# A change to a kernel

A Trainium2 kernel in raw Bass. Each change is traced through the code before it is run; then its result is given, and at the end why.

## The inputs

From the reference program:

~~~python
kernel_name = 'mk_xattn_ffn_d2_seqx_r8_9f516b'
~~~

The reference program's inputs, by name, type and shape:

~~~text
x: float32 [128, 64, 128]
ctx_1024: float32 [128, 64, 128]
L0_ffn_w1: float32 [512, 128]
L0_ffn_conv_w: float32 [512, 1, 3]
L0_ffn_conv_b: float32 [512]
L0_ffn_w2: float32 [128, 512]
L1_ffn_w1: float32 [512, 128]
L1_ffn_w2: float32 [128, 512]
~~~

## The kernel

This version passes the check below. Parts that the changes do not touch are left out, as marked.

~~~python
import concourse.bass as bass
from concourse import mybir
from contextlib import ExitStack
import numpy as np
F32 = mybir.dt.float32
F16 = mybir.dt.float16
ALU = mybir.AluOpType
ACT = mybir.ActivationFunctionType
AX = mybir.AxisListType
P = 128
NB, SEQ, D = 128, 64, 128
HID = 512
HEADS, HD = 16, 8
TILES = NB * SEQ // P
G = 4
NG = TILES // G
SPG = G * P // SEQ
CH = HID // P
SLOT = 32
VW = 2 * (2 * HD + 1)
AVN = 96
EPS = 1e-5
MAGIC = 1.5 * 2 ** 23
HALF_MAGIC = 1.5 * 2 ** 10
C_CREDIT = 1
HBANK = (1, 2, 6, 7)
BACK_LAG = {"B": 3, "D": 3}
LEAD = 2
CBUF = 4
# ... lines 30 to 43 stand in the diff
    es = ExitStack()
    def sb(name, shape, dt=F32):
        return es.enter_context(nc.sbuf_tensor(name, shape, dt))
    def sem(name):
        return es.enter_context(nc.semaphore(name))
    xg = x.rearrange("b s d -> (b s) d").rearrange("(t p) d -> p t d", p=P)
    cg = ctx_.rearrange("b s d -> (b s) d").rearrange("(t p) d -> p t d", p=P)
    og = out.rearrange("b s d -> (b s) d").rearrange("(t p) d -> p t d", p=P)
    with es:
        X = sb("X", [P, TILES, D])
        tables = sb("tables", [P, 5, D])
        cosq, sinq, cosk, sink, ident = (tables[:, n, :] for n in range(5))
        pad16 = sb("pad16", [P, 2 * HEADS * SLOT + D], F16)
        qpad, kpad = pad16[:, 0:HEADS * SLOT], pad16[:, HEADS * SLOT:2 * HEADS * SLOT]
        ident16 = pad16[:, 2 * HEADS * SLOT:]
        wall = sb("wall", [P, 4, HID])
        tern = sb("tern", [P, 4, HID], F16)
        wsum = sb("wsum", [P, 4])
        wscale = sb("wscale", [P, 4])
        wrec = sb("wrec", [P, 4])
        ones = sb("ones", [P, P])
        ones33 = sb("ones33", [33, P], F16)
        cw = sb("cw", [P, CH, 3])
        cwhl = sb("cwhl", [P, 2, CH, 3])
        cwh16 = sb("cwh16", [P, CH, 3], F16)
        cb = sb("cb", [1, HID])
        cbs = sb("cbs", [1, HID])
        cbl = sb("cbl", [1, HID], F16)
        bias33 = sb("bias33", [33, HID], F16)
        wk = sb("wk", [P, 2, 3, CH, D], F16)
        convT = sb("convT", [P, 2, 3, HID], F16)
        wT = sb("wT", [P, 3, HID], F16)
# ... lines 76 to 82 left out
        spare2 = sb("spare2", [P, 1])
        mhalf = sb("mhalf", [P, G])
        n = sb("n", [P, 2, G, D])
        ctxb = sb("ctxb", [P, CBUF, G, D])
# ... lines 87 to 95 left out
        vT = sb("vT", [P, 2, 3, 2, SPG, SEQ], F16)
# ... lines 97 to 105 left out
        rb = sb("rb", [P, G, D])
        qr = sb("qr", [P, G, D])
        kr = sb("kr", [P, G, D])
        qp = sb("qp", [P, 2, G, HEADS, SLOT], F16)
        kp = sb("kp", [P, 2, G, HEADS, SLOT], F16)
        vx = sb("vx", [P, 2, G, HEADS // 2 * VW + AVN - VW])
        qT4 = sb("qT4", [P, 2, 4, P], F16)
        kbd = sb("kbd", [P, G, 4, 2, 4, SEQ], F16)
        q2T = sb("q2T", [P, 2, 4, P], F16)
        pT = sb("pT", [P, 2, 2 * HID])
        nm = sb("nm", [P, 2, HEADS])
        rden = sb("rden", [P, HEADS // 2, 2])
        O = sb("O", [P, 2, G, D])
# ... lines 119 to 129 stand in the diff
        rstd_ready = {s: sem(f"rstd_ready_{s}") for s in stages}
        n_ready = {s: sem(f"n_ready_{s}") for s in stages}
# ... lines 132 to 141 stand in the diff
        f = {}
        for s in "BD":
            f[s] = {k: sem(f"{k}_{s}") for k in
                    ("q_chain", "v_hi", "front", "front_tr", "front_T", "hid", "hid_act", "h_chain", "h_scale", "h_q",
# ... lines 146 to 152 stand in the diff
        c_rden, c_o, c_mh, c_vx = sem("c_rden"), sem("c_o"), sem("c_mh"), sem("c_vx")
        block = es.enter_context(nc.Block())
        def xs(i):
            return X[:, bass.ds(i * G, G), :]
        def xt_(i, t):
            return X[:, bass.ds(i * G + t, 1), :].rearrange("p a d -> p (a d)")
        def nth(i, c):
            return (i - c) // CBUF + 1
        def later(i, t, d):
# ... lines 162 to 190 stand in the diff
                sp.dma_start(og[:, bass.ds(i * G, G), :], xs(i)).then_inc(out_sem, 16)
            sp.wait_ge(out_sem, 16 * NG)
        @block.vector
# ... lines 194 to 252 stand in the diff
                v.wait_ge(ln_chain[s], 2 * i + 1)
                V.tensor_copy(spare[:, :], stats[:, 0, 0:1])
                for t in range(G):
                    o = V.bn_aggr(mv[:, t, :], stats[:, t, :])
                o.then_inc(ln_chain[s], 1)
                v.wait_ge(ln_chain[s], 2 * i + 2)
                V.tensor_scalar(nmean[:, :], mv[:, :, 0], -1.0, None, ALU.mult)
                V.tensor_scalar(veps[:, :], mv[:, :, 1], EPS, None, ALU.add).then_inc(var_ready[s], 1)
            def a_evac(i):
                v.wait_ge(a_ntr, i + 1)
                wait(v, a_x1, i)
                V.tensor_copy(nT[:, :, :], ps[:, 0, :].rearrange("p (t q) -> p t q", t=G)).then_inc(a_nT, 1)
            def a_body(i, c):
                if there(i + 2):
                    ln_stats("A", i + 2)
                if there(i - 1):
                    v.wait_ge(a_o, i)
                    V.tensor_tensor(xs(i - 1), xs(i - 1), ps[:, 3, :].rearrange("p (t d) -> p t d", t=G), ALU.add).then_inc(x_done["A"], 1)
                if there(i):
                    v.wait_ge(a_g, i + 1)
                    for b in range(2):
                        r = slice(SEQ * b, SEQ * (b + 1))
                        o = V.tensor_tensor(hbd[r, :, SEQ * b:SEQ * (b + 1)], ps[r, 2, 0:G * SEQ].rearrange("p (t q) -> p t q", t=G),
                                            g1[r, :, :], ALU.mult)
# ... lines 277 to 284 stand in the diff
                m1 = 0 if s == "B" else 2
                qc = 5 if s == "B" else 3
                def in_abs(i, p):
                    v.wait_ge(n_ready[s], i + 1)
                    V.tensor_reduce(nabs[:, :], n[:, p, :, :], AX.X, ALU.max, apply_absolute_value=True).then_inc(w["q_chain"], 1)
                def scale_in(i, p):
                    v.wait_ge(w["q_chain"], qc * i + 1)
                    V.tensor_scalar(nabs[:, :], nabs[:, :], 1e-5, 1.0 / 127.0, ALU.max, ALU.mult).then_inc(w["q_chain"], 1)
                    v.wait_ge(w["q_chain"], qc * i + 2)
                    V.reciprocal(qs[:, :], nabs[:, :]).then_inc(w["q_chain"], 1)
                    if s == "D":
                        V.tensor_scalar(rsc[:, p, :], nabs[:, :], wscale[:, m1:m1 + 1], None, ALU.mult).then_inc(w["in_scale"], 1)
# ... lines 297 to 310 left out
                def hid_max(i, t):
                    T = 4 * i + t
                    v.wait_ge(w["hid_act"], T + 1)
                    V.tensor_reduce(habs[:, t:t + 1], h[:, t, :], AX.X, ALU.max, apply_absolute_value=True).then_inc(w["h_chain"], 1)
                def hid_scale(i, t):
                    T = 4 * i + t
                    v.wait_ge(w["h_chain"], 2 * T + 1)
                    V.tensor_scalar(hinv[:, t:t + 1], habs[:, t:t + 1], 1e-5, 1.0 / 127.0, ALU.max, ALU.mult).then_inc(w["h_chain"], 1)
                    v.wait_ge(w["h_chain"], 2 * T + 2)
                    V.reciprocal(hs[:, t:t + 1], hinv[:, t:t + 1]).then_inc(w["h_scale"], 1)
                def add_out(i, p):
# ... lines 322 to 325 left out
                    o.then_inc(x_done[s], 1)
                def body(i, c):
                    p = c % 2
                    if there(i - 2):
                        add_out(i - 2, p)
                    if there(i + 1):
                        in_abs(i + 1, 1 - p)
                        scale_in(i + 1, 1 - p)
                        quant_in(i + 1, 1 - p)
                    if there(i):
                        hid_max(i, 0)
                        hid_scale(i, 0)
                    if there(i):
                        hid_max(i, 1)
                        hid_scale(i, 1)
                    if there(i + 2):
                        ln_stats(s, i + 2)
                    if there(i):
                        hid_max(i, 2)
                        hid_scale(i, 2)
# ... lines 346 to 358 stand in the diff
                    for g_ in range(3):
                        rows = slice(SLOT * g_, SLOT * (g_ + 1))
                        o = V.tensor_copy(kbd[rows, u, :, :, g_, :].rearrange("p r b j -> p (r b) j"),
                                          bank16(4)[rows, 0:HID].rearrange("p (u j) -> p u j", j=SEQ))
                    o.then_inc(c_kT, 1)
                def maxima(T, p, t):
                    v.wait_ge(c_s1, T + 1)
                    V.tensor_reduce(nm[:, t % 2, :], ps[:, 0:2, :].rearrange("p a (u j) -> p (a u) j", j=SEQ),
                                    AX.X, ALU.max, negate=True).then_inc(c_max, 1)
                    v.wait_ge(c_max, T + 1)
                    V.tensor_copy(qp[:, p, t, :, 28], nm[:, t % 2, :]).then_inc(c_mh, 1)
                    v.wait_ge(c_mh, T + 1)
                    V.tensor_tensor(qp[:, p, t, :, 29], nm[:, t % 2, :], qp[:, p, t, :, 28], ALU.subtract).then_inc(c_m, 1)
                def normalise(T, p, t, i):
                    v.wait_ge(c_av, T + 1)
                    av = ps[:, 6, 0:HEADS // 2 * VW].rearrange("p (h b w) -> p h b w", h=HEADS // 2, b=2)
                    V.reciprocal(rden[:, :, :], av[:, :, :, 2 * HD]).then_inc(c_rden, 1)
                    if t == 0:
                        wait(v, x_done["C"], C_CREDIT + (i - 1))
                    v.wait_ge(c_rden, T + 1)
                    for b in range(2):
                        for hp in range(2):
                            src = slice(SEQ * hp, SEQ * (hp + 1))
                            o = V.tensor_tensor(
                                O[SEQ * b:SEQ * (b + 1), p, t, :].rearrange("p (h w d) -> p h w d", w=2, d=HD)[:, :, hp, :],
                                av[src, :, b, HD * hp:HD * (hp + 1)],
                                rden[src, :, b:b + 1].broadcast_to([SEQ, HEADS // 2, HD]), ALU.mult)
                    o.then_inc(c_o, 1)
                def body(i, c):
                    p = c % 2
                    for t in range(G):
                        T = G * i + t
                        if there(i - 1):
                            normalise(T - 4, 1 - p, t, i - 1)
                        g1_, t1 = later(i, t, 1)
                        if there(g1_):
                            evac_k(T + 1, t1)
                        if t == 0 and there(i + 2):
# ... lines 397 to 408 stand in the diff
            def power(s, i):
                g.wait_ge(var_ready[s], i + 1)
                POOL.tensor_tensor(rstd[:, :], veps[:, :], mhalf[:, :], ALU.pow).then_inc(rstd_ready[s], 1)
                g.wait_ge(rstd_ready[s], 2 * i + 1)
                POOL.tensor_tensor(nbias[:, :], nmean[:, :], rstd[:, :], ALU.mult).then_inc(rstd_ready[s], 1)
            def a_body(i, c):
                if there(i + 2):
                    power("A", i + 2)
            def ffn(s):
                w = f[s]
                lag = BACK_LAG[s]
                m2 = 1 if s == "B" else 3
                def low(i):
                    g.wait_ge(w["v_hi"], i + 1)
                    POOL.tensor_tensor(vhl[:, 1, :, :], vq[:, :, :], vhl[:, 0, :, :], ALU.subtract).then_inc(w["front"], 1)
                def quant_in(i, p):
                    g.wait_ge(w["in_scale"], i + 1)
                    wait(g, w["front_tr"], i)
                    POOL.tensor_tensor(spare2[:, :], qs[:, 0:1], qs[:, 0:1], ALU.mult)
                    for t in range(G):
                        o = POOL.tensor_scalar(vhl[:, 0, t, :], n[:, p, t, :], qs[:, t:t + 1], HALF_MAGIC, ALU.mult, ALU.add)
                    o.then_inc(w["front"], 1)
                def quant(i, t, p):
                    T = 4 * i + t
                    g.wait_ge(w["h_scale"], T + 1)
                    wait(g, w["h_tr"], T - 3)
                    POOL.tensor_tensor(hr[:, G * p + t:G * p + t + 1], hinv[:, t:t + 1], wscale[:, m2:m2 + 1], ALU.mult)
                    POOL.tensor_scalar(hq[:, t, :], h[:, t, :], hs[:, t:t + 1], HALF_MAGIC, ALU.mult, ALU.add).then_inc(w["h_q"], 1)
                def body(i, c):
                    p = c % 2
                    if there(i + 1):
                        if s == "B":
                            low(i + 1)
                        else:
                            quant_in(i + 1, 1 - p)
                    if there(i):
                        quant(i, 0, p)
                    if there(i):
                        quant(i, 1, p)
                    if there(i + 2):
                        power(s, i + 2)
# ... lines 450 to 456 stand in the diff
                        return a.unsqueeze(1).broadcast_to([P, G, D])
                    POOL.tensor_tensor(ra[:, :, :], src, table(cos), ALU.mult)
                    for w in range(2):
                        for t in range(G):
                            s_ = src[:, t, :].rearrange("p (h w d) -> p h w d", w=2, d=HD // 2)[:, :, 1 - w, :]
                            t_ = sin.rearrange("p (h w d) -> p h w d", w=2, d=HD // 2)[:, :, w, :]
                            d_ = rb[:, t, :].rearrange("p (h w d) -> p h w d", w=2, d=HD // 2)[:, :, w, :]
                            o = POOL.tensor_tensor(d_, s_, t_, ALU.mult)
                    o.then_inc(c_rope, 1)
                def rope_q(i, p):
                    g.wait_ge(n_ready["C"], i + 1)
                    rope(i, n[:, p, :, :], cosq, sinq)
                    g.wait_ge(c_rope, 2 * i + 2)
                    wait(g, c_lo, 2 * i)
                    POOL.tensor_tensor(qr[:, :, :], ra[:, :, :], rb[:, :, :], ALU.add).then_inc(c_qr, 1)
                    g.wait_ge(c_qr, i + 1)
                def rope_k(i, c):
                    g.wait_ge(c_ctx[c], 16 * nth(i, c))
                    rope(i, ctxb[:, c, :, :], cosk, sink)
                    g.wait_ge(c_rope, 2 * i + 1)
                    wait(g, c_lo, 2 * i - 1)
                    POOL.tensor_tensor(kr[:, :, :], ra[:, :, :], rb[:, :, :], ALU.add).then_inc(c_kr, 1)
                    g.wait_ge(c_kr, i + 1)
                g.sem_inc(x_done["C"], C_CREDIT)
                def add(i, p):
                    g.wait_ge(c_o, 4 * i + 4)
                    POOL.tensor_tensor(xs(i), xs(i), O[:, p, :, :], ALU.add).then_inc(x_done["C"], 1)
                def low_k(i, p):
                    g.wait_ge(c_hik, i + 1)
                    POOL.tensor_tensor(kp[:, p, :, :, 16:24].rearrange("p t h d -> p (t h) d"), kr[:, :, :].rearrange("p t (h d) -> p (t h) d", d=HD),
                                       kp[:, p, :, :, 0:8].rearrange("p t h d -> p (t h) d"), ALU.subtract).then_inc(c_lo, 1)
                def low_q(i, p):
                    g.wait_ge(c_hiq, i + 1)
                    POOL.tensor_tensor(qp[:, p, :, :, 8:16].rearrange("p t h d -> p (t h) d"), qr[:, :, :].rearrange("p t (h d) -> p (t h) d", d=HD),
                                       qp[:, p, :, :, 0:8].rearrange("p t h d -> p (t h) d"), ALU.subtract).then_inc(c_lo, 1)
                def body(i, c):
                    p = c % 2
                    if there(i + 1):
                        low_k(i + 1, 1 - p)
                    if there(i + 2):
                        power("C", i + 2)
                        rope_k(i + 2, (c + 2) % CBUF)
                    if there(i + 1):
                        low_q(i + 1, 1 - p)
                    if there(i + 2):
# ... lines 502 to 518 stand in the diff
                    o = S.activation(n[:, p, t, :], xt_(i, t), ACT.Identity, bias=nbias[:, t:t + 1], scale=rstd[:, t:t + 1])
                o.then_inc(n_ready[s], 1)
            def a_body(i, c):
                p = c % 2
                if there(i):
                    a.wait_ge(a_x1, i + 1)
                    wait(a, a_h, i)
                    S.activation(g1[:, :, :], ps[:, 2, 0:G * SEQ].rearrange("p (t q) -> p t q", t=G), ACT.Gelu_apprx_tanh).then_inc(a_g, 1)
                if there(i + 1):
                    a.wait_ge(a_ctr, i + 2)
                    S.copy(cT[:, :, :], ps[:, 1, :].rearrange("p (t q) -> p t q", t=G)).then_inc(a_cT, 1)
# ... lines 530 to 532 left out
            def ffn(s):
                w = f[s]
                lag = BACK_LAG[s]
                taps = 3 if s == "B" else 1
                def front(i, p, tap):
                    a.wait_ge(w["front_tr"], i + 1)
                    if s == "B":
                        src = bank16(0).rearrange("p (b q) -> p b q", q=SEQ)
                        dst = vT[:, p, tap, :, :, :].rearrange("p a b q -> p (a b) q")
                        o = S.copy(dst[:, :, max(1 - tap, 0):SEQ + min(1 - tap, 0)],
                                   src[:, :, max(tap - 1, 0):SEQ + min(tap - 1, 0)])
                    else:
                        o = S.activation(qT[:, p, :, :], bank16(0)[:, 0:HID].rearrange("p (t q) -> p t q", t=G), ACT.Copy, bias=-HALF_MAGIC)
                    o.then_inc(w["front_T"], 1)
                def act(i, t, p):
                    T = 4 * i + t
                    a.wait_ge(w["hid"], T + 1)
                    wait(a, w["h_q"], T - 3)
                    if s == "B":
                        S.activation(h[:, t, :], ps[:, HBANK[t], :], ACT.Silu, scale=wscale[:, 0:1]).then_inc(w["hid_act"], 1)
                    else:
                        S.activation(h[:, t, :], ps[:, HBANK[t], :], ACT.Gelu, scale=rsc[:, p, t:t + 1]).then_inc(w["hid_act"], 1)
                def back(T, k):
                    a.wait_ge(w["h_tr"], T + 1)
                    S.activation(hqT[:, k, :, :], bank16(3)[:, k * HID:(k + 1) * HID].rearrange("p (c q) -> p c q", c=CH), ACT.Copy, bias=-HALF_MAGIC).then_inc(w["h_T"], 1)
                def body(i, c):
                    p = c % 2
                    for t in range(G):
                        T = G * i + t
                        if t == 3 and there(i + 1):
                            for tap in range(min(taps, 2)):
                                front(i + 1, 1 - p, tap)
                        if there(i):
                            act(i, t, p)
                        if t == 3 and there(i + 1) and s == "B":
                            front(i + 1, 1 - p, 2)
                        if there(later(i, t, -lag)[0]):
# ... lines 570 to 576 stand in the diff
                    wait(a, c_q2tr, 4 * (i - 1))
                    q3 = qr[:, :, :].rearrange("p t (h d) -> p (t h) d", d=HD)
                    qd = qp[:, p, :, :, :].rearrange("p t h s -> p (t h) s")
                    S.copy(qd[:, :, 0:8], q3)
                    S.copy(qd[:, :, 16:24], q3).then_inc(c_hiq, 1)
                def high_k(i, p):
                    a.wait_ge(c_kr, i + 1)
                    wait(a, c_ktr, 4 * (i - 1))
                    k3 = kr[:, :, :].rearrange("p t (h d) -> p (t h) d", d=HD)
                    kd = kp[:, p, :, :, :].rearrange("p t h s -> p (t h) s")
                    S.copy(kd[:, :, 0:8], k3)
                    S.copy(kd[:, :, 8:16], k3).then_inc(c_hik, 1)
                def values(i, p, c, b):
# ... lines 590 to 598 left out
                    if b == 1:
                        o.then_inc(c_vx, 1)
                def evac_k(T, u):
                    a.wait_ge(c_ktr, T + 1)
                    wait(a, c_s2, T - 3)
                    S.copy(kbd[3 * SLOT:, u, :, :, 3, :].rearrange("p r b j -> p (r b) j"),
                           bank16(4)[3 * SLOT:, 0:HID].rearrange("p (u j) -> p u j", j=SEQ)).then_inc(c_kTa, 1)
                def evac_q(T, k):
                    a.wait_ge(c_qtr, T + 1)
                    wait(a, c_s1, T - 1)
                    S.copy(qT4[:, k, :, :].rearrange("p r q -> p (r q)"), bank16(7)[:, 0:HID]).then_inc(c_qT, 1)
                def evac_q2(T, k):
                    a.wait_ge(c_q2tr, T + 1)
                    wait(a, c_s2, T - 1)
                    S.copy(q2T[:, k, :, :].rearrange("p r q -> p (r q)"), bank16(5)[:, 0:HID]).then_inc(c_q2T, 1)
                def exps(T, k):
# ... lines 615 to 621 stand in the diff
                        T = G * i + t
                        g1_, t1 = later(i, t, 1)
                        if there(g1_):
                            evac_k(T + 1, t1)
                            evac_q(T + 1, t1 % 2)
                        if there(later(i, t, -1)[0]):
                            evac_q2(T - 1, (t - 1) % 2)
                        if there(later(i, t, -2)[0]):
                            exps(T - 2, t % 2)
                        if there(i + 1):
                            if t == 0:
                                high_k(i + 1, 1 - p)
                            if t == 1:
                                high_q(i + 1, 1 - p)
                            if t >= 2:
# ... lines 637 to 669 stand in the diff
                    t_.wait_ge(a_h, i)
                    wait(t_, x_done["A"], i - 1)
                    for t in range(G):
                        o = T_.matmul(ps[:, 3, t * D:(t + 1) * D], hbd[:, t, :], ctxb[:, (c - 1) % CBUF, t, :], start=True, stop=True)
                    o.then_inc(a_o, 1)
                if there(i):
                    t_.wait_ge(a_nT, i + 1)
                    t_.wait_ge(a_cT, i + 1)
                    for t in range(G):
                        for b in range(2):
                            r = slice(SEQ * b, SEQ * (b + 1))
                            o = T_.matmul(ps[r, 2, t * SEQ:(t + 1) * SEQ], cT[:, t, r], nT[:, t, r], start=True, stop=True)
                    o.then_inc(a_x1, 1)
                if there(i + 1):
                    t_.wait_ge(a_ctx[(c + 1) % CBUF], 16 * nth(i + 1, (c + 1) % CBUF))
# ... lines 685 to 687 left out
                    t_.wait_ge(n_ready["A"], i + 2)
# ... lines 689 to 691 left out
            def ffn(s):
# ... lines 693 to 703 left out
                def hidden(i, t, p):
# ... lines 705 to 707 left out
                    if s == "B":
# ... lines 709 to 716 left out
                        T_.matmul(hid, ones33[:, :], bias33[:, :], start=False, stop=True).then_inc(w["hid"], 1)
                    else:
                        if t == 0:
                            t_.wait_ge(w["front_T"], i + 1)
                        T_.matmul(hid, qT[:, p, t, :], wT[:, 1, :], start=True, stop=True).then_inc(w["hid"], 1)
# ... lines 722 to 728 left out
                def mm2(T, t, i, p):
                    k = t % 2
                    t_.wait_ge(w["h_T"], T + 1)
                    if t == 0:
                        wait(t_, x_done[s], i - 1)
# ... lines 734 to 738 left out
                def body(i, c):
                    p = c % 2
                    for t in range(G):
                        T = G * i + t
                        if there(i):
                            hidden(i, t, p)
                        g3, t3 = later(i, t, -lag - 1)
                        if there(g3):
                            mm2(T - lag - 1, t3, g3, p if t > lag else 1 - p)
                        g2, t2 = later(i, t, -lag)
                        if there(g2):
# ... lines 750 to 756 stand in the diff
                        o = T_.transpose(bank16(bank)[:, r * P:(r + 1) * P], src[:, p, t, 4 * r:4 * r + 4, :].rearrange("p h s -> p (h s)"), ident16)
                    o.then_inc(done, 1)
                def tr_kq(T, p, t, i):
                    if t == 0:
                        t_.wait_ge(c_lo, 2 * i + 2)
                    wait(t_, c_kT, T)
                    wait(t_, c_kTa, T)
                    tr(kp, 4, p, t, c_ktr)
                    wait(t_, c_qT, T)
                    tr(qp, 7, p, t, c_qtr)
# ... lines 767 to 781 left out
                def s2(T, k, t):
                    t_.wait_ge(c_q2T, T + 1)
                    wait(t_, c_exp, T)
                    for r in range(4):
                        for b in range(2):
                            c = slice(SEQ * b, SEQ * (b + 1))
                            for h_ in range(4):
                                at = ((r % 2) * 4 + h_) * SEQ
# ... lines 790 to 799 left out
                def body(i, c):
                    p = c % 2
                    for t in range(G):
                        T = G * i + t
                        if there(i):
                            s1(T, t % 2, t)
                        g1_, t1 = later(i, t, 1)
                        if there(g1_):
                            tr_kq(T + 1, p if t1 else 1 - p, t1, g1_)
                        gm, tm = later(i, t, -1)
                        if there(gm):
                            tr_q2(T - 1, p if t else 1 - p, tm)
                        gm, tm = later(i, t, -2)
                        if there(gm):
                            s2(T - 2, t % 2, tm)
                        gm, tm = later(i, t, -3)
                        if there(gm):
# ... lines 817 to 831 stand in the diff
    fr = np.outer(np.arange(SEQ, dtype=f4), inv).astype(f4)
    emb = np.concatenate([fr, fr], -1)
    sign = np.concatenate([-np.ones(HD // 2, f4), np.ones(HD // 2, f4)])
    cos = np.tile(np.cos(emb), (2, HEADS)).astype(f4)
    sin = np.tile(np.sin(emb) * sign, (2, HEADS)).astype(f4)
    sc = f4(1.0 / np.sqrt(f4(HD)))
    tab = np.concatenate([cos * sc, sin * sc, cos, sin, np.eye(P, dtype=f4)], 1).astype(f4)
    slope = np.array([2.0 ** (-8.0 * i / HEADS) for i in range(1, HEADS + 1)], f4)
    pos = (np.arange(P) % SEQ).astype(f4)
    b = (pos[:, None] * slope[None, :]).astype(f4)
    hi = b.astype(f2)
    lo = (b - hi.astype(f4)).astype(f2)
# ... lines 844 to 849 left out
    pads = np.concatenate([q.reshape(P, -1), k.reshape(P, -1), np.eye(P, dtype=f2)], 1)
    return tab, pads
_INS = ["x", "ctx_1024", "L0_ffn_w1", "L0_ffn_conv_w", "L0_ffn_conv_b", "L0_ffn_w2", "L1_ffn_w1", "L1_ffn_w2"]
def kernel(**inputs):
# ... lines 854 to 856 left out
    tab, pads = constants()
# ... lines 858 to 864 left out
~~~

## The check

Each version is built for the chip and then run in the instruction-level simulator with its race detector on. The run must end, and the outputs must be finite and agree with the reference within bounds. A version can fail by a data race, a semaphore race, a deadlock, NaN or inf, wrong values, a read of memory that it has not written, or a refusal by the build. The simulator fills memory that was never written with NaN and refuses most reads of bytes that still belong to an earlier tile.

## Change 1, to the kernel above

~~~diff
--- before.py
+++ after.py
@@ -30,14 +30,32 @@
 def wait(eng, sem, count):
     if not (isinstance(count, int) and count <= 0):
         eng.wait_ge(sem, count)
-def over_groups(eng, body):
-    for i in range(-LEAD, LEAD):
-        body(i, i % CBUF)
-    with eng.Fori(0, (NG - 2 * LEAD) // CBUF) as j:
-        for u in range(LEAD, LEAD + CBUF):
-            body(CBUF * j + u, u % CBUF)
-    for i in range(NG - LEAD, NG + LEAD):
-        body(i, i % CBUF)
+def run_stages(eng, bodies, between, extra):
+    names = list(bodies)
+    if names[0] != "A":
+        for i in sorted(extra):
+            extra[i]()
+    def one(s, i):
+        bodies[s](i, i % CBUF)
+        if s == "A" and i in extra:
+            extra[i]()
+    for k, s in enumerate(names):
+        if k == 0:
+            one(s, -2)
+            one(s, -1)
+        for i in range(LEAD):
+            one(s, i)
+        with eng.Fori(0, (NG - 2 * LEAD) // CBUF) as j:
+            for u in range(LEAD, LEAD + CBUF):
+                bodies[s](CBUF * j + u, u % CBUF)
+        for i in range(NG - LEAD, NG):
+            one(s, i)
+        for i in range(LEAD):
+            if k + 1 < len(names):
+                bodies[names[k + 1]](i - LEAD, (i - LEAD) % CBUF)
+            one(s, NG + i)
+        if k + 1 < len(names):
+            between(names[k + 1])
 def there(i):
     return not isinstance(i, int) or 0 <= i < NG
 def program(nc, x, ctx_, w1a, conv_w, conv_b, w2a, w1b, w2b, tab, pads, out, stages="ABCD"):
@@ -119,11 +137,11 @@
         ps = es.enter_context(nc.psum_tensor("ps", [P, 8, 512], F32))
         def bank16(b):
             return ps[:, b, :].bitcast(F16)
-        x_in, tab_in, pad_in, w_in = sem("x_in"), sem("tab_in"), sem("pad_in"), sem("w_in")
+        x_in = [sem(f"x_in{k}") for k in range(3)]
+        tab_in, pad_in, w_in, slots_in, zeros = sem("tab_in"), sem("pad_in"), sem("w_in"), sem("slots_in"), sem("zeros")
         bias_in, sets = sem("bias_in"), sem("sets")
         w_abs, w_tot, w_dve, w_ready = sem("w_abs"), sem("w_tot"), sem("w_dve"), sem("w_ready")
         w_tr, w_ev = sem("w_tr"), sem("w_ev")
-        weights_done = sem("weights_done")
         out_sem = sem("out_sem")
         ln_chain = {s: sem(f"ln_chain_{s}") for s in stages}
         var_ready = {s: sem(f"var_ready_{s}") for s in stages}
@@ -132,10 +150,7 @@
         x_done = {s: sem(f"x_done_{s}") for s in stages}
         before = {s: stages[k - 1] if k else None for k, s in enumerate(stages)}
         def stage_start(eng, s):
-            if before[s]:
-                eng.wait_ge(x_done[before[s]], NG + (C_CREDIT if before[s] == "C" else 0))
-            else:
-                eng.wait_ge(weights_done, 1)
+            eng.wait_ge(x_done[before[s]], NG + (C_CREDIT if before[s] == "C" else 0))
         a_ctx = [sem(f"a_ctx{c}") for c in range(CBUF)]
         a_ntr, a_ctr, a_nT, a_cT = sem("a_ntr"), sem("a_ctr"), sem("a_nT"), sem("a_cT")
         a_x1, a_g, a_h, a_o = sem("a_x1"), sem("a_g"), sem("a_h"), sem("a_o")
@@ -146,7 +161,7 @@
                      "h_tr", "h_T", "o_done", "in_scale")}
         c_ctx = [sem(f"c_ctx{c}") for c in range(CBUF)]
         c_rope, c_qr, c_kr = sem("c_rope"), sem("c_qr"), sem("c_kr")
-        c_hiq, c_hik, c_lo, c_pads = sem("c_hiq"), sem("c_hik"), sem("c_lo"), sem("c_pads")
+        c_hiq, c_hik, c_lo = sem("c_hiq"), sem("c_hik"), sem("c_lo")
         c_qtr, c_ktr, c_qT, c_kT, c_kTa = sem("c_qtr"), sem("c_ktr"), sem("c_qT"), sem("c_kT"), sem("c_kTa")
         c_s1, c_max, c_m = sem("c_s1"), sem("c_max"), sem("c_m")
         c_q2tr, c_q2T, c_s2, c_exp, c_av = sem("c_q2tr"), sem("c_q2T"), sem("c_s2"), sem("c_exp"), sem("c_av")
@@ -162,29 +177,40 @@
             return i + (t + d) // G, (t + d) % G
         @block.sync
         def _(sp):
-            sp.dma_start(wall[:, 0, :].rearrange("p (c d) -> p c d", c=CH), w1a.rearrange("(c p) d -> p c d", p=P)).then_inc(w_in, 16)
-            sp.dma_start(wall[:, 1, :], w2a).then_inc(w_in, 16)
-            sp.dma_start(wall[:, 2, :].rearrange("p (c d) -> p c d", c=CH), w1b.rearrange("(c p) d -> p c d", p=P)).then_inc(w_in, 16)
-            sp.dma_start(wall[:, 3, :], w2b).then_inc(w_in, 16)
-            sp.dma_start(cw[:, :, :], conv_w.rearrange("(c p) o k -> p c (o k)", p=P)).then_inc(w_in, 16)
-            sp.dma_start(cb[:, :], conv_b.rearrange("(a n) -> a n", a=1)).then_inc(w_in, 16)
-            sp.dma_start(tables[:, :, :], tab.rearrange("p (n d) -> p n d", n=5)).then_inc(tab_in, 16)
-            sp.dma_start(pad16[:, :], pads).then_inc(pad_in, 16)
-            sp.dma_start(X[:, :, :], xg).then_inc(x_in, 16)
-            sp.wait_ge(w_ready, 1)
-            sp.dma_start(bias33[32:33, :], cbl[:, :]).then_inc(bias_in, 16)
-            def ctx_loads(s, arrived, used):
-                stage_start(sp, s)
-                for i in range(CBUF):
-                    sp.dma_start(ctxb[:, i, :, :], cg[:, i * G:(i + 1) * G, :]).then_inc(arrived[i], 16)
+            def x_load(k, lo, hi):
+                sp.dma_start(X[:, lo * G:hi * G, :], xg[:, lo * G:hi * G, :]).then_inc(x_in[k], 16)
+            def ctx_load(i, arrived):
+                sp.dma_start(ctxb[:, i, :, :], cg[:, i * G:(i + 1) * G, :]).then_inc(arrived[i], 16)
+            def ctx_ring(arrived, used):
                 with sp.Fori(0, NG // CBUF - 1) as j:
                     for c in range(CBUF):
                         sp.wait_ge(used, CBUF * j + (c + 1))
                         sp.dma_start(ctxb[:, c, :, :], cg[:, bass.ds(j * (CBUF * G) + (CBUF + c) * G, G), :]).then_inc(arrived[c], 16)
+            x_load(0, 0, 2)
+            sp.dma_start(tables[:, :, :], tab.rearrange("p (n d) -> p n d", n=5)).then_inc(tab_in, 16)
             if "A" in stages:
-                ctx_loads("A", a_ctx, a_o)
+                ctx_load(0, a_ctx)
+                ctx_load(1, a_ctx)
+            x_load(1, 2, 3)
+            if "A" in stages:
+                ctx_load(2, a_ctx)
+                ctx_load(3, a_ctx)
+            x_load(2, 3, NG)
+            sp.dma_start(pad16[:, :], pads).then_inc(pad_in, 16)
+            for buf, at in ((qp, 0), (kp, HEADS * SLOT)):
+                for p in range(2):
+                    for t in range(G):
+                        sp.dma_start(buf[:, p, t, :, :].rearrange("p h s -> p (h s)"), pads[:, at:at + HEADS * SLOT]).then_inc(slots_in, 16)
+            if "A" in stages:
+                ctx_ring(a_ctx, a_o)
+            sp.wait_ge(w_ready, 1)
+            sp.dma_start(bias33[32:33, :], cbl[:, :]).then_inc(bias_in, 16)
             if "C" in stages:
-                ctx_loads("C", c_ctx, c_vx)
+                if "A" in stages:
+                    sp.wait_ge(a_o, NG)
+                for i in range(CBUF):
+                    ctx_load(i, c_ctx)
+                ctx_ring(c_ctx, c_vx)
             last = stages[-1]
             with sp.Fori(0, NG) as i:
                 sp.wait_ge(x_done[last], i + 1 + (C_CREDIT if last == "C" else 0))
@@ -194,59 +220,49 @@
         def _(v):
             V = nc.vector
             V.memset(ones[:, :], 1.0)
-            V.memset(mhalf[:, :], -0.5)
             V.memset(hbd[:, :, :], 0.0)
             V.memset(ones33[:, :], 1.0)
-            V.memset(bias33[:, :], 0.0)
-            V.memset(vT[:, :, :, :, :, :], 0.0)
-            V.memset(kbd[:, :, :, :, :, :], 0.0)
-            V.memset(vx[:, :, :, :], 0.0).then_inc(sets, 1)
-            v.wait_ge(sets, 1)
-            for b in range(2):
-                V.memset(vx[SEQ * b:SEQ * (b + 1), :, :, 0:HEADS // 2 * VW].rearrange(
-                    "p a t (h w) -> p (a t) h w", w=VW)[:, :, :, b * (2 * HD + 1) + 2 * HD], 1.0).then_inc(sets, 1)
-            v.wait_ge(w_in, 6 * 16)
-            V.tensor_reduce(wsum[:, :], wall[:, :, :], AX.X, ALU.add, apply_absolute_value=True).then_inc(w_abs, 1)
-            v.wait_ge(w_tot, 1)
-            V.tensor_scalar(wscale[:, :], ps[:, 0, 0:4], 1.0 / (HID * D), 1e-5, ALU.mult, ALU.max).then_inc(w_dve, 1)
-            v.wait_ge(w_dve, 1)
-            V.reciprocal(wrec[:, :], wscale[:, :]).then_inc(w_dve, 1)
-            v.wait_ge(w_dve, 2)
-            for m in range(4):
-                t = V.tensor_scalar(wall[:, m, :], wall[:, m, :], wrec[:, m:m + 1], MAGIC, ALU.mult, ALU.add)
-            t.then_inc(w_dve, 1)
-            v.wait_ge(w_dve, 3)
-            V.tensor_scalar(wall[:, :, :], wall[:, :, :], -MAGIC, 1.0, ALU.add, ALU.min).then_inc(w_dve, 1)
-            v.wait_ge(w_dve, 4)
-            V.tensor_scalar(tern[:, :, :], wall[:, :, :], -1.0, None, ALU.max)
-            V.tensor_copy(cwh16[:, :, :], cw[:, :, :])
-            V.tensor_scalar(cbs[:, :], cb[:, :], wrec[0:1, 0:1], None, ALU.mult).then_inc(w_dve, 1)
-            v.wait_ge(w_dve, 5)
-            V.tensor_copy(cwhl[:, 0, :, :], cwh16[:, :, :])
-            V.tensor_tensor(cwhl[:, 1, :, :], cw[:, :, :], cwh16[:, :, :], ALU.subtract)
-            V.tensor_copy(bias33[0:1, :], cbs[:, :]).then_inc(w_dve, 1)
-            v.wait_ge(w_dve, 6)
-            V.tensor_tensor(cbl[:, :], cbs[:, :], bias33[0:1, :], ALU.subtract).then_inc(w_ready, 1)
-            for hl in range(2):
-                for k in range(3):
-                    for c in range(CH):
-                        t = V.tensor_scalar(wk[:, hl, k, c, :], tern[:, 0, c * D:(c + 1) * D],
-                                            cwhl[:, hl, c, k:k + 1], None, ALU.mult)
-            t.then_inc(w_ready, 1)
-            v.wait_ge(w_tr, 1)
-            for b in range(3):
-                V.tensor_copy(convT[:, :, :, :].rearrange("p a k n -> p (a k n)")[:, b * 1024:(b + 1) * 1024], bank16(1 + b))
-            V.tensor_copy(wT[:, 0:2, :].rearrange("p a n -> p (a n)"), bank16(4))
-            V.tensor_copy(wT[:, 2, :], bank16(5)[:, 0:HID]).then_inc(w_ev, 1)
-            v.wait_ge(w_ev, 1)
-            v.wait_ge(bias_in, 16)
-            v.wait_ge(tab_in, 16)
-            v.wait_ge(pad_in, 16)
-            v.wait_ge(sets, 3)
-            v.wait_ge(x_in, 16)
-            V.memset(wsum[:, :], 0.0).then_inc(weights_done, 1)
+            V.memset(bias33[:, :], 0.0).then_inc(sets, 1)
+            def weight_sums():
+                v.wait_ge(sets, 1)
+                v.wait_ge(w_in, 6 * 16)
+                V.tensor_reduce(wsum[:, :], wall[:, :, :], AX.X, ALU.add, apply_absolute_value=True).then_inc(w_abs, 1)
+            def weight_scales():
+                v.wait_ge(w_tot, 1)
+                V.tensor_scalar(wscale[:, :], ps[:, 7, 0:4], 1.0 / (HID * D), 1e-5, ALU.mult, ALU.max).then_inc(w_dve, 1)
+                v.wait_ge(w_dve, 1)
+                V.reciprocal(wrec[:, :], wscale[:, :]).then_inc(w_dve, 1)
+                v.wait_ge(w_dve, 2)
+                for m in range(4):
+                    t = V.tensor_scalar(wall[:, m, :], wall[:, m, :], wrec[:, m:m + 1], MAGIC, ALU.mult, ALU.add)
+                t.then_inc(w_dve, 1)
+                v.wait_ge(w_dve, 3)
+                V.tensor_scalar(wall[:, :, :], wall[:, :, :], -MAGIC, 1.0, ALU.add, ALU.min).then_inc(w_dve, 1)
+            def weight_ternary():
+                v.wait_ge(w_dve, 4)
+                V.tensor_scalar(tern[:, :, :], wall[:, :, :], -1.0, None, ALU.max)
+                V.tensor_copy(cwh16[:, :, :], cw[:, :, :])
+                V.tensor_scalar(cbs[:, :], cb[:, :], wrec[0:1, 0:1], None, ALU.mult).then_inc(w_dve, 1)
+                v.wait_ge(w_dve, 5)
+                V.tensor_copy(cwhl[:, 0, :, :], cwh16[:, :, :])
+                V.tensor_tensor(cwhl[:, 1, :, :], cw[:, :, :], cwh16[:, :, :], ALU.subtract)
+                V.tensor_copy(bias33[0:1, :], cbs[:, :]).then_inc(w_dve, 1)
+                v.wait_ge(w_dve, 6)
+                V.tensor_tensor(cbl[:, :], cbs[:, :], bias33[0:1, :], ALU.subtract).then_inc(w_ready, 1)
+            def weight_conv():
+                for hl in range(2):
+                    for k in range(3):
+                        for c in range(CH):
+                            t = V.tensor_scalar(wk[:, hl, k, c, :], tern[:, 0, c * D:(c + 1) * D],
+                                                cwhl[:, hl, c, k:k + 1], None, ALU.mult)
+                t.then_inc(w_ready, 1)
             def ln_stats(s, i):
                 wait(v, n_ready[s], i)
+                if isinstance(i, int) and i < LEAD and before[s]:
+                    v.wait_ge(x_done[before[s]], i + 1 + (C_CREDIT if before[s] == "C" else 0))
+                if isinstance(i, int) and not before[s]:
+                    for k in {0: [0], 2: [1], 3: [2]}.get(i, []):
+                        v.wait_ge(x_in[k], 16)
                 for t in range(G):
                     o = V.bn_stats(stats[:, t, :], xt_(i, t))
                 o.then_inc(ln_chain[s], 1)
@@ -277,8 +293,6 @@
                     o.then_inc(a_h, 1)
                 if there(i + 1):
                     a_evac(i + 1)
-            if "A" in stages:
-                over_groups(v, a_body)
             def ffn(s):
                 w = f[s]
                 lag = BACK_LAG[s]
@@ -346,13 +360,8 @@
                     if there(i):
                         hid_max(i, 3)
                         hid_scale(i, 3)
-                over_groups(v, body)
+                return body
             def c_stage():
-                for p in range(2):
-                    for t in range(G):
-                        V.tensor_copy(qp[:, p, t, :, :].rearrange("p h s -> p (h s)"), qpad)
-                        o = V.tensor_copy(kp[:, p, t, :, :].rearrange("p h s -> p (h s)"), kpad)
-                o.then_inc(c_pads, 1)
                 def evac_k(T, u):
                     v.wait_ge(c_ktr, T + 1)
                     wait(v, c_s2, T - 3)
@@ -397,12 +406,10 @@
                             ln_stats("C", i + 2)
                         if there(i):
                             maxima(T, p, t)
-                over_groups(v, body)
-            for s in stages:
-                if s in "BD":
-                    ffn(s)
-                if s == "C":
-                    c_stage()
+                return body
+            bodies = {s: a_body if s == "A" else c_stage() if s == "C" else ffn(s) for s in stages}
+            run_stages(v, bodies, lambda s: stage_start(v, s), {-2: weight_sums, -1: weight_scales, 0: weight_ternary, 1: weight_conv,
+                                                                17: lambda: v.wait_ge(zeros, 6)})
         @block.gpsimd
         def _(g):
             POOL = nc.gpsimd
@@ -450,7 +457,7 @@
                     if there(i):
                         quant(i, 2, p)
                         quant(i, 3, p)
-                over_groups(g, body)
+                return body
             def c_stage():
                 def rope(i, src, cos, sin):
                     def table(a):
@@ -502,17 +509,32 @@
                         rope_q(i + 2, p)
                     if there(i - 1):
                         add(i - 1, 1 - p)
-                over_groups(g, body)
-            for s in stages:
-                if s == "A":
-                    over_groups(g, a_body)
-                elif s in "BD":
-                    ffn(s)
-                else:
-                    c_stage()
+                return body
+            POOL.memset(spare2[:, :], 0.0)
+            POOL.memset(mhalf[:, :], -0.5).then_inc(zeros, 1)
+            g.wait_ge(zeros, 1)
+            def zero_taps():
+                POOL.memset(vT[:, :, :, :, :, :], 0.0).then_inc(zeros, 1)
+            def zero_keys():
+                POOL.memset(kbd[:, :, :, :, :, :], 0.0).then_inc(zeros, 1)
+            def value_constants():
+                POOL.memset(vx[:, :, :, :], 0.0).then_inc(zeros, 1)
+                g.wait_ge(zeros, 4)
+                for b in range(2):
+                    POOL.memset(vx[SEQ * b:SEQ * (b + 1), :, :, 0:HEADS // 2 * VW].rearrange(
+                        "p a t (h w) -> p (a t) h w", w=VW)[:, :, :, b * (2 * HD + 1) + 2 * HD], 1.0).then_inc(zeros, 1)
+                g.wait_ge(zeros, 6)
+            bodies = {s: a_body if s == "A" else c_stage() if s == "C" else ffn(s) for s in stages}
+            run_stages(g, bodies, lambda s: stage_start(g, s), {-1: zero_taps, 0: zero_keys, 1: value_constants})
         @block.scalar
         def _(a):
             S = nc.scalar
+            S.dma_start(wall[:, 0, :].rearrange("p (c d) -> p c d", c=CH), w1a.rearrange("(c p) d -> p c d", p=P)).then_inc(w_in, 16)
+            S.dma_start(wall[:, 1, :], w2a).then_inc(w_in, 16)
+            S.dma_start(wall[:, 2, :].rearrange("p (c d) -> p c d", c=CH), w1b.rearrange("(c p) d -> p c d", p=P)).then_inc(w_in, 16)
+            S.dma_start(wall[:, 3, :], w2b).then_inc(w_in, 16)
+            S.dma_start(cw[:, :, :], conv_w.rearrange("(c p) o k -> p c (o k)", p=P)).then_inc(w_in, 16)
+            S.dma_start(cb[:, :], conv_b.rearrange("(a n) -> a n", a=1)).then_inc(w_in, 16)
             def ln_apply(s, i, p):
                 a.wait_ge(rstd_ready[s], 2 * i + 2)
                 for t in range(G):
@@ -570,7 +592,7 @@
                             back(T - lag, (t - lag) % 2)
                         if t == 3 and there(i + 2):
                             ln_apply(s, i + 2, p)
-                over_groups(a, body)
+                return body
             def c_stage():
                 def high_q(i, p):
                     a.wait_ge(c_qr, i + 1)
@@ -615,7 +637,6 @@
                     a.wait_ge(c_s2, T + 1)
                     wait(a, c_av, T - 1)
                     S.activation(pT[:, k, :].rearrange("p (g q) -> p g q", g=2), ps[:, 2:4, :], ACT.Exp).then_inc(c_exp, 1)
-                a.wait_ge(c_pads, 1)
                 def body(i, c):
                     p = c % 2
                     for t in range(G):
@@ -637,33 +658,42 @@
                                 values(i + 1, 1 - p, (c + 1) % CBUF, t - 2)
                         if t == 1 and there(i + 2):
                             ln_apply("C", i + 2, p)
-                over_groups(a, body)
-            for s in stages:
-                stage_start(a, s)
-                if s == "A":
-                    over_groups(a, a_body)
-                elif s in "BD":
-                    ffn(s)
-                else:
-                    c_stage()
+                return body
+            def weight_evac():
+                a.wait_ge(w_tr, 1)
+                for b in range(3):
+                    S.copy(convT[:, :, :, :].rearrange("p a k n -> p (a k n)")[:, b * 1024:(b + 1) * 1024], bank16(4 + b))
+                S.copy(wT[:, 0:2, :].rearrange("p a n -> p (a n)"), bank16(7))
+                S.copy(wT[:, 2, :], bank16(2)[:, HID:2 * HID]).then_inc(w_ev, 1)
+                a.wait_ge(zeros, 6)
+                a.wait_ge(slots_in, 2 * 2 * G * 16)
+            bodies = {s: a_body if s == "A" else c_stage() if s == "C" else ffn(s) for s in stages}
+            run_stages(a, bodies, lambda s: stage_start(a, s), {16: weight_evac})
         @block.tensor
         def _(t_):
             T_ = nc.tensor
-            t_.wait_ge(sets, 1)
-            t_.wait_ge(w_abs, 1)
-            T_.matmul(ps[:, 0, 0:4], ones[:, :], wsum[:, :], start=True, stop=True).then_inc(w_tot, 1)
-            t_.wait_ge(pad_in, 16)
-            t_.wait_ge(w_ready, 2)
-            for hl in range(2):
-                for k in range(3):
+            t_.wait_ge(tab_in, 16)
+            def weight_total():
+                t_.wait_ge(sets, 1)
+                t_.wait_ge(w_abs, 1)
+                T_.matmul(ps[:, 7, 0:4], ones[:, :], wsum[:, :], start=True, stop=True).then_inc(w_tot, 1)
+            def weight_transposes():
+                t_.wait_ge(pad_in, 16)
+                t_.wait_ge(w_ready, 2)
+                for hl in range(2):
+                    for k in range(3):
+                        for c in range(CH):
+                            m = (hl * 3 + k) * CH + c
+                            T_.transpose(bank16(4 + m // 8)[:, (m % 8) * P:(m % 8 + 1) * P], wk[:, hl, k, c, :], ident16)
+                for m in range(3):
                     for c in range(CH):
-                        m = (hl * 3 + k) * CH + c
-                        T_.transpose(bank16(1 + m // 8)[:, (m % 8) * P:(m % 8 + 1) * P], wk[:, hl, k, c, :], ident16)
-            for m in range(3):
-                for c in range(CH):
-                    q = m * CH + c
-                    o = T_.transpose(bank16(4 + q // 8)[:, (q % 8) * P:(q % 8 + 1) * P], tern[:, m + 1, c * P:(c + 1) * P], ident16)
-            o.then_inc(w_tr, 1)
+                        q = m * CH + c
+                        o = T_.transpose(bank16(7 if q < 8 else 2)[:, (q if q < 8 else q - 4) * P:(q + 1 if q < 8 else q - 3) * P],
+                                         tern[:, m + 1, c * P:(c + 1) * P], ident16)
+                o.then_inc(w_tr, 1)
+            def weights_there():
+                t_.wait_ge(w_ev, 1)
+                t_.wait_ge(bias_in, 16)
             def a_body(i, c):
                 p = c % 2
                 if there(i - 1):
@@ -750,7 +780,7 @@
                             tr_back(T - lag, t2)
                         if t == 2 and there(i + 1):
                             front(i + 1, 1 - p)
-                over_groups(t_, body)
+                return body
             def c_stage():
                 def tr(src, bank, p, t, done):
                     for r in range(4):
@@ -817,15 +847,9 @@
                             if tm == 0:
                                 t_.wait_ge(c_vx, gm + 1)
                             av(T - 3, tm % 2, p if t == 3 else 1 - p, tm)
-                over_groups(t_, body)
-            for s in stages:
-                stage_start(t_, s)
-                if s == "A":
-                    over_groups(t_, a_body)
-                elif s in "BD":
-                    ffn(s)
-                else:
-                    c_stage()
+                return body
+            bodies = {s: a_body if s == "A" else c_stage() if s == "C" else ffn(s) for s in stages}
+            run_stages(t_, bodies, lambda s: stage_start(t_, s), {-2: weight_total, 15: weight_transposes, 17: weights_there})
 def constants():
     f4, f2 = np.float32, np.float16
     inv = (1.0 / 10000.0 ** (np.arange(0, HD, 2, dtype=f4) / f4(HD))).astype(f4)
~~~

### Trace

1. Hunks, in order.
- `run_stages` replaces `over_groups`. It interleaves the next stage's trips -2 and -1 with trips 16 and 17, and adds per-engine `extra` hooks.
- Semaphores: `x_in` becomes three, `slots_in` and `zeros` are new, `weights_done` and `c_pads` go.
- `stage_start` waits only on `x_done[before]`.
- Sync: X arrives in three loads, `qp`/`kp` pads come by 16 DMAs, the bias DMA follows the A ring, C's ctx loads follow `a_o >= 16`.
- Vector: weight preparation moves to hooks -2..1, `wscale` reads bank 7, `ln_stats` gains waits, hook 17 waits on `zeros`.
- Pool: memsets of `spare2`, `mhalf`, `vT`, `kbd`, `vx`.
- Scalar: weight DMAs, and `weight_evac` at hook 16 reading banks 4-7 and 2.
- Tensor: a `tab_in` wait, hooks -2, 15, 17, transposes into banks 4-7 and 2.

2. Trip order. NG = 64/4 = 16. Each engine runs A(-2..1), the loop over 2..13, A14, A15, B(-2), A16, B(-1), A17, `stage_start(B)`, B0. All hook keys (-2..1, 15, 16, 17) are Python-int trips, so each fires once.

3. X loads. The ranges are groups 0-1, group 2 and groups 3-15. `{0: [0], 2: [1], 3: [2]}` is looked up in `ln_stats("A", i + 2)`. Group 3 is reached at A(1), an int trip, so `x_in[2]` is awaited before the loop begins.

4. Start-up cycle? Tensor hook -2 needs `w_abs`, given by vector hook -2 after `w_in >= 96` (six DMAs of 16). Vector A(-1) needs `a_ntr >= 1` from tensor A(-1), which follows that hook. `w_tot` is then available for hook -1. Sync's ring needs `a_o` up to 12, then `w_ready >= 1`, and `bias_in` is awaited only at tensor hook 17. No wait depends on itself.

5. `zeros` counts: `mhalf` 1, `vT` 2, `kbd` 3, `vx` 4, the two ones columns 5 and 6. These match `g.wait_ge(zeros, 4)` and the waits for 6. Scalar first writes `vT` in B(-1), after hook 16's `a.wait_ge(zeros, 6)`. Vector writes `kbd` in stage C, after hook 17.

6. Removed waits. `c_pads` is replaced by `a.wait_ge(slots_in, 2 * 2 * G * 16)` = 256, the full count of 16 DMAs, ahead of `high_k`. Pool, tensor and vector reach `qp`/`kp` through `c_hik`, `c_lo` and `c_s1`. `bias33`'s memset is covered by `v.wait_ge(sets, 1)`, before the `w_ready` that releases the DMA. `ident16` is covered by `pad_in` at hook 15, before tensor `front` in B(-1). Pool reads `tables` in C behind `tab_in`, `a_o` and `x_done["A"] >= 16`. Scalar is a legal HWDGE issuer, and no Pool memset touches PSUM.

7. Bank 7. `weight_total` writes `ps[:, 7, 0:4]` and vector reads it after `w_tot`. The later transposes wait `w_ready >= 2`, raised by vector after that read and its `w_dve` waits. Banks 4-6 have no printed use in stage A. B's `hidden` starts after `t_.wait_ge(w_ev, 1)` at hook 17.

8. Bank 2 in `weight_transposes`. For q = 8..11 the target is `bank16(2)[:, (q - 4) * P:(q - 3) * P]`, f16 columns 512..1024, bytes 1024..2048, on all 128 partitions. This matches `bank16(2)[:, HID:2 * HID]` in `weight_evac`, so the values line up.
 Tensor A(15) writes `ps[r, 2, t * SEQ:(t + 1) * SEQ]`, bytes 0..1024, then `a_x1` reaches 16. `there(16)` is false, so hook 15 follows directly.
 `a_x1 >= 16` releases scalar's `S.activation(g1, ps[:, 2, 0:G * SEQ], Gelu_apprx_tanh)`. `a_g >= 16` then releases vector's two `tensor_tensor` reads of `ps[r, 2, 0:G * SEQ]`.
 Does anything hold the transposes behind these reads? The hook's waits are `pad_in >= 16` and `w_ready >= 2`, both met since about trip 1. The last printed wait on the readers is `t_.wait_ge(a_h, i)` = 15, which covers group 14 only. `a_h >= 16` comes in A16, after the hook.
 Do the disjoint bytes make it safe? The Trainium skill, "PSUM — Partial Sum Buffer", states that a TensorE write and a ScalarE or VectorE read in one bank and quadrant collide even on disjoint columns. It states that the guard must be by bank and quadrant. Here all four quadrants are shared.
 Does bank 3's use in halves contradict this? `mm2(T - 4)` waits `h_T >= T - 3`, so `back(T - 4)` is complete before `tr_back(T - 3)` is issued. That sharing has an ordering wait in the middle trips, and bank 2 has none.
 The four transposes into bank 2 are unordered against group 15's scalar and vector reads.

9. Scalar's own bank 2 read in `weight_evac` against vector's A15 read. Scalar B(-2) waits `rstd_ready["B"] >= 2`, which descends from `var_ready["B"]` in vector B(-2), after vector A15. The same PSUM page gives VectorE's queue as strict FIFO, and `ln_chain` waits lie between. This pair is ordered.

10. A to B overlap. `stats`, `nmean` and `veps` are rewritten in vector B(-2), after `a_evac(15)` waited `a_ntr >= 16`, which follows `n_ready["A"] >= 16`. The slots `n[:, 0]` and `n[:, 1]` are rewritten after those same transposes. Bank 0 is rewritten by `front` after tensor's `a_nT >= 16`.

11. B to C overlap. Tensor C(-1) at t = 3 runs `tr_kq(0)` into banks 4 and 7, before B17. It waits `c_lo >= 2` from `low_q(0)`, which follows `power("C", 1)` and so vector C(-1), after `add_out(14, 0)` in B16. Bank 7's last reader, `act(15, 3)`, precedes `high_k` on scalar. Group 15 uses parity 1 and is read in B17. The bank that `mm2` picks for each parity is in lines left out, so nothing is concluded from it.

12. C to D overlap. `ln_stats("D", 0)` waits `x_done["C"] >= 2`, the credit plus Pool's `add(0)`. The credit `sem_inc` now issues when `bodies` is built, once. Tensor `front` in D(-1) writes bank 0 after C16. Its order against `maxima(63)` rests on the wait inside `tr_q2`, which is left out. `hidden` in D0 follows `x_done["C"] >= 17`. C's ctx loads follow `a_o >= 16`, the last use of `ctxb` in A.

13. Weighing. The counts agree, no cycle appears, and no unwritten read appears in the printed lines. One fault stands: TensorE's transposes into bank 2 at hook 15 against the scalar and vector reads of bank 2 for group 15. The ordering is missing on every schedule. An overlap in time is only possible, because 32 other transposes precede the four. The bytes are disjoint, so a byte-level check would pass it. The forecast is a PSUM bank conflict reported at the end of stage A.

Verdict before the run: it fails with a data race (chance of passing: 27 in 100).

### Result

The version failed with a data race.

~~~text
PsumBankConflict: PSUM bank conflict (core 0): PE WRITE(ps) and the earlier Activation READ(ps) both use PSUM bank 2, partitions 0-31, and nothing orders them: the earlier instruction is Activation instruction #102 and engine PE is only synchronized with Activation instructions through #101.
Prior Instruction I-4684 : ACT Activation wait:S[a_h]>=15 out=[dt.float32@g1_set:[[256, 128], [1, 256]]] in=[dt.float32@ps_set+1024:[[4096, 128], [1, 256]], 0, 1, 0] func=ActivationFunctionType.Gelu_apprx_tanh  update:S[a_g]++1
Current Instruction I-6627 :  PE Matmult out=[dt.float16@ps_set+2560:[[8192, 128], [1, 128]]] in=[dt.float16@pad16_set+1024:[[1152, 128], [1, 128]], dt.float16@tern_set+1536:[[2048, 128], [1, 128]]] start_tensor_calc=True stop_tensor_calc=True is_transpose=True tile_size=(128, 128) tile_position=(0, 0) 
~~~

## Trying a fix

Step 8 found this fault. PE's I-6627 is a bank 2 transpose; Activation's I-4684, #102, is group 15's Gelu, and its `a_h` >= 15 is its own wait. Before the tern transposes, PE needs `a_h` >= `NG`: it covers the Gelu through `a_g` and both vector reads.

~~~diff
--- before.py
+++ after.py
@@ -686,4 +686,6 @@
                             m = (hl * 3 + k) * CH + c
                             T_.transpose(bank16(4 + m // 8)[:, (m % 8) * P:(m % 8 + 1) * P], wk[:, hl, k, c, :], ident16)
+                if "A" in stages:
+                    t_.wait_ge(a_h, NG)
                 for m in range(3):
                     for c in range(CH):
~~~

Vector raises `a_h` to 16 after its bank 2 reads, themselves behind `a_g` >= 16, so both engines are done before TensorE writes bank 2. No cycle arises: that count needs `a_x1` 16 and `a_o` 15, both issued by tensor in trip 15 before the hook. Banks 4 to 7 keep their order through `w_ready` and `w_ev`. The remaining risk is a hidden fault at the B, C or D seams, where some lines are left out; a pass is likelier. Chance of passing: 83 in 100.

The patched version passed the check.

The run confirms that the wait for `a_h` at `NG`, 16, closes the bank 2 conflict, and that the start-up and stage seams hide no further fault that the check sees; the patched version was not run on a chip. It is a cure. It also holds back the eight bank 7 transposes, which this fault does not require; a wait ahead of `q` = 8 would suffice (not run). The guard's false branch was not exercised.

## Why change 1 failed

The deciding rule comes from the Trainium skill, "PSUM — Partial Sum Buffer": two engines in one bank and quadrant at once collide even on disjoint columns. On a chip an overlap would raise `PSUM_COLLISION` and could give the reader wrong data (not run).

The kernel before the change also transposed into bank 2, but `weights_done` held stage A back until `w_ev`, so no stage A read of that bank could meet those transposes.

The trace in hindsight. Step 8 decided it: the bank, the byte ranges, the hook's two waits and the unordered scalar read hold. The wait for `a_h` at 16 that it found only in A16 now also stands in the hook.

The message names the scalar reader alone. The vector reads that step 8 put beside it are not reported, and the same wait orders them in the patched version.

Step 8's aside on `tr_back` leaned on left-out lines. Steps 11 and 12 left open `mm2`'s bank and `tr_q2`'s wait. The patched version keeps those lines, and the check reports no fault there. Step 13's doubt about a byte-level check is settled: the message goes by bank and partitions.

To carry over. When setup matmuls or transposes move inside a running stage, list the reads and writes of each target PSUM bank and quadrant by other engines, and find for each a chain of waits that puts it before or after the moved writes. Free columns in the same bank and quadrant do not stand in for that order.
